# A change to a kernel

A Trainium2 kernel in raw Bass. Each change is traced through the code before it is run; then its result is given, and at the end why.

## The inputs

From the reference program:

~~~python
kernel_name = 'mk_macaron_d1_jaxref_r8_d6e7a3'
_drawn_inputs = setup_inputs
def setup_inputs(seed: int=0):
    np.random.seed(seed)
    _w = jnp.asarray
    def _L0_attn_setup():
        import jax, jax.numpy as jnp
        import numpy as np
        C = 128
        H = 16
        K = 2
        B, N = (4, 512)
        def _heads(t):
            shp = t.shape
            d = shp[-1] // H
            t = t.reshape(shp[:-1] + (H, d))
            return jnp.swapaxes(t, -2, -3)
        key = jax.random.key(seed)
        ks_ = jax.random.split(key, 12)
        s = 1.0 / np.sqrt(C)
        inp = {'x': jax.random.normal(ks_[0], (B, N, C), dtype=jnp.float32), 'Wq': jax.random.normal(ks_[1], (C, C), dtype=jnp.float32) * s, 'bq': jnp.zeros((C,), dtype=jnp.float32), 'Wk': jax.random.normal(ks_[2], (K, C, C), dtype=jnp.float32) * s, 'bk': jnp.zeros((K, C), dtype=jnp.float32), 'Wv': jax.random.normal(ks_[3], (K, C, C), dtype=jnp.float32) * s, 'bv': jnp.zeros((K, C), dtype=jnp.float32), 'Wo': jax.random.normal(ks_[4], (C, C), dtype=jnp.float32) * s, 'bo': jnp.zeros((C,), dtype=jnp.float32), 'ln_g': jnp.ones((C,), dtype=jnp.float32), 'ln_b': jnp.zeros((C,), dtype=jnp.float32)}
        return inp
    _L0_attn_in = _L0_attn_setup()
    def _L0_ffn_setup():
        import jax, jax.numpy as jnp
        import numpy as np
        B, T, DIM = (2, 256, 128)
        H, DH, E, K = (16, 64, 8, 2)
        key = jax.random.key(seed)
        ks = jax.random.split(key, 7)
        s = 0.02
        return {'x': jax.random.normal(ks[0], (B, T, DIM), jnp.float32), 'Wq': jax.random.normal(ks[1], (H, DH, DIM), jnp.float32) * s, 'Wk': jax.random.normal(ks[2], (H, DH, DIM), jnp.float32) * s, 'Wv': jax.random.normal(ks[3], (E, DH, DIM), jnp.float32) * s, 'Ws': jax.random.normal(ks[4], (H, E, DIM), jnp.float32) * s, 'Wd': jax.random.normal(ks[5], (H, E, DIM), jnp.float32) * s, 'Wo': jax.random.normal(ks[6], (E, DIM, DH), jnp.float32) * s}
    _L0_ffn_in = _L0_ffn_setup()
    _d = {'L0_attn_x': _L0_attn_in['x'], 'L0_attn_Wq': _L0_attn_in['Wq'], 'L0_attn_bq': _L0_attn_in['bq'], 'L0_attn_Wk': _L0_attn_in['Wk'], 'L0_attn_bk': _L0_attn_in['bk'], 'L0_attn_Wv': _L0_attn_in['Wv'], 'L0_attn_bv': _L0_attn_in['bv'], 'L0_attn_Wo': _L0_attn_in['Wo'], 'L0_attn_bo': _L0_attn_in['bo'], 'L0_attn_ln_g': _L0_attn_in['ln_g'], 'L0_attn_ln_b': _L0_attn_in['ln_b'], 'L0_ffn_Wq': _L0_ffn_in['Wq'], 'L0_ffn_Wk': _L0_ffn_in['Wk'], 'L0_ffn_Wv': _L0_ffn_in['Wv'], 'L0_ffn_Ws': _L0_ffn_in['Ws'], 'L0_ffn_Wd': _L0_ffn_in['Wd'], 'L0_ffn_Wo': _L0_ffn_in['Wo']}
    _x0 = _d['L0_attn_x']
    _d['L0_attn_x'] = jax.random.normal(jax.random.fold_in(jax.random.key(seed), 1), (32, 256, 128), dtype=_x0.dtype)
    del _x0
    return _d
def setup_inputs(seed=0):
    import zlib
    import numpy as np
    out = dict(_drawn_inputs(seed))
    spreads = {'L0_attn_bq': (0.0, 0.1),
     'L0_attn_bk': (0.0, 0.614),
     'L0_attn_bv': (0.0, 0.597),
     'L0_attn_bo': (0.0, 0.1),
     'L0_attn_ln_g': (1.0, 0.2),
     'L0_attn_ln_b': (0.0, 0.1)}
    factors = {'L0_ffn_Wq': 8.0,
     'L0_ffn_Wk': 8.0,
     'L0_ffn_Wv': 4.11,
     'L0_ffn_Ws': 5.856,
     'L0_ffn_Wd': 6.32,
     'L0_ffn_Wo': 4.148}
    for name, (base, spread) in spreads.items():
        noise = np.random.default_rng([zlib.crc32(name.encode()), seed]).standard_normal(out[name].shape)
        drawn = base * np.exp(spread * noise) if base else spread * noise
        out[name] = jnp.asarray(drawn.astype(out[name].dtype))
    for name, factor in factors.items():
        out[name] = (out[name] * factor).astype(out[name].dtype)
    return out
~~~

## The kernel

This version passes the check below. Parts that the changes do not touch are left out, as marked.

~~~python
from contextlib import ExitStack
import concourse.bass as bass
from concourse import mybir
F32 = mybir.dt.float32
F32R = mybir.dt.float32r
BF16 = mybir.dt.bfloat16
ALU = mybir.AluOpType
ACT = mybir.ActivationFunctionType
AX_X = mybir.AxisListType.X
P = 128
EPS = 1e-5
BANKS = 4
XRING = 10
LOWEST = -3.0e38
LEAD = 7
PICKS = 13
SHARES = 4
MASKS = 4
def macaron_kernel(nc, x, WqT, WkT, WvT, WgT, WoT, aWq, aWkv, aWo, b_q, b_kv, b_k, b_o, ln_g, ln_b,
                   ident_d, diagv_d, diago_d, ramp_d, heads_d, out):
    NSEQ, T, C = x.shape
    NT = T // P
    E, DH = WoT.shape[1], WoT.shape[0]
    H = WqT.shape[1] // DH
    QSCALE = float(DH) ** -0.5
    SSCALE = (1.0 / 512.0) ** 2
    assert C == P and 2 * DH == P and T == 2 * P and H == 16 and E == 8 and NSEQ >= LEAD
    ctx = ExitStack()
    with ctx:
        def sb(name, shape, dtype=F32):
            return ctx.enter_context(nc.sbuf_tensor(name, shape, dtype))
        def semaphore(name):
            return ctx.enter_context(nc.semaphore(name))
        def dram(name, shape):
            return nc.dram_tensor(name, shape, F32, kind="Internal").ap()
# ... lines 36 to 41 left out
        wq = sb("wq", [P, 2, H * DH], F32R)
        wk = sb("wk", [P, 2, H * DH], F32R)
        wv = sb("wv", [P, 2, E * DH], F32R)
        wg = sb("wg", [P, 2, H * 2 * E], F32R)
# ... lines 46 to 55 left out
        power = sb("power", [P, NT])
        X = sb("X", [P, XRING, NT, C])
        XN = sb("XN", [P, NT, C])
        XT = sb("XT", [P, 3, 2, T], F32R)
        STAT = sb("STAT", [P, 3, NT, 6])
        MV = sb("MV", [P, 3, NT, 2])
        RSTD = sb("RSTD", [P, 3, NT])
        QK = sb("QK", [P, 2, 2, T])
        NMAX = sb("NMAX", [P, 2, 2, NT])
        PB = sb("PB", [P, 2, 2, NT, T])
        PT = sb("PT", [P, 4, NT, T])
        SUM = sb("SUM", [P, 2, NT, H])
        V = sb("V", [P, 2, H, NT, DH])
        GS = sb("GS", [P, 2 * H * NT, E])
        GM = sb("GM", [P, 2 * H * NT, E])
        EQ = sb("EQ", [P, 2 * H * NT, E], BF16)
        FW = sb("FW", [P, 2 * H * NT, E], BF16)
        F1 = sb("F1", [P, 2 * H * NT, E], BF16)
        F2 = sb("F2", [P, 2 * H * NT, E], BF16)
        MAXV = sb("MAXV", [P, 2, 2 * H * NT])
        MAXR = sb("MAXR", [P, 2 * H * NT], BF16)
        SG = sb("SG", [P, 2, H * NT])
        T1 = sb("T1", [P, H * NT, E])
        T2 = sb("T2", [P, H * NT, E])
        MIX = sb("MIX", [P, E, NT, H])
        MASK = sb("MASK", [P, MASKS, H * NT, E], BF16)
        RSUM = sb("RSUM", [P, H * NT])
        MASKR = sb("MASKR", [P, H, NT, E])
        PJ = sb("PJ", [P, E, NT, DH])
        PR = sb("PR", [P, 8, NT * DH])
        MT = sb("MT", [P, 8, NT * H])
        BT = sb("BT", [P, 16, 8, H])
        VM = sb("VM", [P, 2, 4, 2, NT * DH])
        AO = sb("AO", [P, 2, 4 * NT * DH])
        AR = sb("AR", [P, 16, NT * DH])
        MASKT = sb("MASKT", [P, 16, NT * E])
        MB = sb("MB", [P, 32, E, 8])
        OT = sb("OT", [P, E, P])
        AXN = sb("AXN", [P, NT, C + 1])
        AXT = sb("AXT", [P, T])
        GRAM = sb("GRAM", [P, C + 1])
        GK = sb("GK", [P, 2 * C])
        KSUM = sb("KSUM", [P, 2])
        SV = sb("SV", [P, 2, C])
        S0 = sb("S0", [P, C])
        ST = sb("ST", [P, C])
        AQ = sb("AQ", [P, T])
        AA = sb("AA", [P, NT, C])
        AAN = sb("AAN", [P, NT, C])
        AAT = sb("AAT", [P, T])
# ... lines 106 to 110 left out
        psS = ctx.enter_context(nc.psum_tensor("psS", [P, 2, 2, NT, T], F32))
        psT = ctx.enter_context(nc.psum_tensor("psT", [P, BANKS, 512], F32))
# ... lines 113 to 121 left out
        NPASS = len(order)
        total = 4 * NPASS
        QUARTERS = range(-12, total + 6)
        nth = {}
# ... lines 126 to 128 left out
        attn_pass = {a: p for p, a in nth.items()}
        def runs(p):
            return 0 <= p < NPASS
        def attends(p):
            return runs(p) and order[p][1]
        def works(n):
            return 0 <= n < total
        def items_of(n):
# ... lines 137 to 145 left out
                items.append(("product", n - 1))
            if r == 2 and runs(p - 1):
                items += [("expand", p - 1, b) for b in range(2)]
            if works(n + 1):
                items += [("qk", 2 * n + 2), ("qk", 2 * n + 3)]
            if r == 0:
                if runs(p + 2):
# ... lines 153 to 159 left out
                    items.append(("expert", p + 2, 1))
                if attends(p - 3):
                    items.append(("attn_out", p - 3))
            if r == 2:
                if runs(p + 3):
                    items.append(("xturn", p + 3))
                if attends(p - 2):
                    items += [("attn_x", p - 2), ("attn_gram", p - 2)]
            if r == 3:
                if runs(p + 3):
                    items.append(("gates", p + 3))
# ... lines 171 to 181 left out
        s_const = semaphore("s_const")
        s_late = semaphore("s_late")
        s_x = [semaphore(f"s_x{i}") for i in range(XRING)]
        s_out = [semaphore(f"s_out{i}") for i in range(XRING)]
        s_full = [semaphore(f"s_full{i}") for i in range(BANKS)]
        s_free = [semaphore(f"s_free{i}") for i in range(BANKS)]
        s_value = [semaphore(f"s_value{i}") for i in range(2)]
        s_vw = [semaphore(f"s_vw{i}") for i in range(2)]
        s_aow = [semaphore(f"s_aow{i}") for i in range(2)]
        s_bt = [semaphore(f"s_bt{i}") for i in range(2)]
        s_mb = [semaphore(f"s_mb{i}") for i in range(2)]
        (s_whi, s_split, s_resid, s_power, s_score, s_max, s_exp, s_stat, s_rstd, s_xn, s_xhi,
         s_pick, s_share, s_sig, s_mixw, s_mt, s_pjw, s_pr, s_rsum, s_maskr, s_maskw, s_maskt, s_ar,
         s_astat, s_arstd, s_axn, s_bstat, s_brstd, s_bxn, s_st0, s_ksum, s_one, s_xa) = (semaphore(name) for name in (
             "s_whi", "s_split", "s_resid", "s_power", "s_score", "s_max", "s_exp", "s_stat", "s_rstd", "s_xn", "s_xhi",
             "s_pick", "s_share", "s_sig", "s_mixw", "s_mt", "s_pjw", "s_pr", "s_rsum", "s_maskr", "s_maskw", "s_maskt", "s_ar",
             "s_astat", "s_arstd", "s_axn", "s_bstat", "s_brstd", "s_bxn", "s_st0", "s_ksum", "s_one", "s_xa"))
        def bank(*item):
            return psT[:, place[item] % BANKS, :]
        def wait_full(eng, *item):
            if item in place:
                eng.wait_ge(s_full[place[item] % BANKS], place[item] // BANKS + 1)
        def wait_freed(eng, *item):
            if item in place:
                eng.wait_ge(s_free[place[item] % BANKS], place[item] // BANKS + 1)
        def wait_vacant(eng, *item):
            if place[item] >= BANKS:
                eng.wait_ge(s_free[place[item] % BANKS], place[item] // BANKS)
        def full(*item):
            return s_full[place[item] % BANKS]
        def freed(*item):
            return s_free[place[item] % BANKS]
        def wait_x(eng, p):
            s, first = order[p]
            if first:
                eng.wait_ge(s_x[s % XRING], 16 * (s // XRING + 1))
            else:
                eng.wait_ge(s_xa, s + 1)
        def x_of(p):
            return X[:, order[p][0] % XRING]
        def x_rows(t, s):
            return t[s].rearrange("(p n) c -> p (n c)", n=NT)
# ... lines 224 to 238 left out
            def store_values(q, half):
                for a in range(2):
                    wait_freed(eng, "values", q, half, a)
                eng.dma_start(Vd[q % 2].rearrange("(k q x) -> q k x", q=P, x=NT * DH)[:, 8 * half:8 * half + 8, :],
                              VM[:, half].rearrange("p g a x -> p (g a) x")).then_inc(s_vw[half], 16)
            def load_values(q, half):
                rows = slice(64 * half, 64 * half + 64)
                eng.wait_ge(s_split, 4)
                eng.wait_ge(s_vw[half], 16 * (q + 1))
                wait_full(eng, "product", 4 * (q - 2) + 3)
                eng.dma_start(V[rows, q % 2].rearrange("p h n d -> p (h n d)"),
                              Vd[q % 2].rearrange("(p x) -> p x", p=P)[rows]).then_inc(s_value[q % 2], 16)
# ... lines 251 to 326 left out
        def tensor_program(eng):
            def scores(n, ab):
                wait_freed(eng, "qk", 2 * n + ab)
                if n >= 1:
                    eng.wait_ge(s_exp, 8 * (n - 1) + 4 * ab + 4)
                for it in range(NT):
                    for j in range(2):
                        own = slice(64 * j, 64 * j + 64)
                        last = eng.matmul(psS[:, ab, j, it, :], QK[own, ab, 0, it * P:(it + 1) * P], QK[own, ab, 1, :], start=True, stop=True)
                last.then_inc(s_score)
            def values(q, half):
                wait_vacant(eng, "values", q, half, 0)
                wait_vacant(eng, "values", q, half, 1)
                eng.wait_ge(s_bt[half], q + 1)
                eng.wait_ge(s_pr, 16 * (q + 1))
                for k in range(8):
                    for u in range(2):
                        for a in range(2):
                            rows = slice(64 * a, 64 * a + 64)
                            last = eng.matmul(bank("values", q, half, a)[64 * u:64 * u + 64, k * DH:(k + 1) * DH],
                                              BT[rows, 8 * half + k, 4 * u:4 * u + 4].rearrange("p t h -> p (t h)"),
                                              PR[rows, 4 * half + k // NT, k % NT * DH:(k % NT + 1) * DH], start=True, stop=True)
                            if k == 7 and u == 1:
                                last.then_inc(full("values", q, half, a))
# ... lines 351 to 361 left out
            def product(m):
# ... lines 363 to 366 left out
                M = bank("product", m)
# ... lines 368 to 376 left out
            def expand(q, b):
                wait_vacant(eng, "expand", q, b)
                if b == 0:
                    eng.wait_ge(s_ar, 16 * (q + 1))
                eng.wait_ge(s_mb[b], q + 1)
                for k in range(8):
                    for i in range(NT):
                        dst = bank("expand", q, b)[64 * i:64 * i + 64].rearrange("p (e k) -> p e k", e=E)
                        last = eng.matmul(dst[:, :, 8 * k:8 * k + 8], AR[:, 8 * b + k, i * DH:(i + 1) * DH], MB[:, 2 * (8 * b + k) + i, :, :],
                                          start=True, stop=True)
                last.then_inc(full("expand", q, b))
            def split_mm(dst, left, right):
                eng.matmul(dst, left(0), right(0), start=True, stop=False)
                eng.matmul(dst, left(0), right(1), start=False, stop=False)
                return eng.matmul(dst, left(1), right(0), start=False, stop=True)
            def project(m):
                q, i = divmod(m, 8)
                wait_vacant(eng, "qk", m)
                if i == 0:
                    eng.wait_ge(s_split, 4)
                    wait_freed(eng, "xturn", q)
                M = bank("qk", m)
                split_mm(M[:, 0:T], lambda c: wq[:, c, i * P:(i + 1) * P], lambda c: XT[:, q % 3, c, :])
                split_mm(M[:, T:2 * T], lambda c: wk[:, c, i * P:(i + 1) * P], lambda c: XT[:, q % 3, c, :]).then_inc(full("qk", m))
            def turn(n, t):
                ab, j = divmod(t, 2)
                wait_vacant(eng, "turn", n, t)
                eng.wait_ge(s_exp, 8 * n + 2 * t + 2)
                M = bank("turn", n, t)
                for it in range(NT):
                    for jt in range(NT):
                        last = eng.transpose(M[:, jt * T + it * P:jt * T + (it + 1) * P], PB[:, ab, j, it, jt * P:(jt + 1) * P], ident[:, :])
                last.then_inc(full("turn", n, t))
            def turn_rows(dst, source):
                eng.transpose(dst[:, 0:P], source[:, 0, :], ident[:, :])
                return eng.transpose(dst[:, P:2 * P], source[:, 1, :], ident[:, :])
            for n in QUARTERS:
# ... lines 414 to 425 left out
                if r == 2 and runs(p - 1):
                    expand(p - 1, 0)
                    expand(p - 1, 1)
                if works(n + 1):
                    project(2 * n + 2)
                    project(2 * n + 3)
                if r in (0, 1) and runs(p + 2):
                    q = p + 2
                    wait_vacant(eng, "expert", q, r)
                    split_mm(bank("expert", q, r), lambda c: XT[:, q % 3, c, r * P:(r + 1) * P], lambda c: wv[:, c, :]).then_inc(full("expert", q, r))
                if r == 0 and attends(p - 3):
                    q = p - 3
                    M = bank("attn_state", q)
                    wait_vacant(eng, "attn_state", q)
                    wait_freed(eng, "attn_keys", q)
                    for k in range(2):
                        last = eng.matmul(M[:, k * C:(k + 1) * C], GK[:, k * C:(k + 1) * C], awkv[:, (2 + k) * C:(3 + k) * C], start=True, stop=True)
                    last.then_inc(full("attn_state", q))
                    wait_vacant(eng, "attn_q", q)
                    wait_freed(eng, "attn_x", q)
                    eng.matmul(bank("attn_q", q)[:, 0:T], awq[:, :], AXT[:, :]).then_inc(full("attn_q", q))
                if r == 0 and attends(p - 4):
                    q = p - 4
                    M = bank("attn_w", q)
                    wait_vacant(eng, "attn_w", q)
                    wait_freed(eng, "attn_turn", q)
                    eng.matmul(M[:, 0:C], AAT[:, 0:P], awo[:, :])
                    eng.matmul(M[:, C:2 * C], AAT[:, P:2 * P], awo[:, :]).then_inc(full("attn_w", q))
                if r == 1 and attends(p - 3):
                    q = p - 3
                    M = bank("attn_out", q)
                    wait_vacant(eng, "attn_out", q)
                    wait_freed(eng, "attn_q", q)
                    eng.wait_ge(s_st0, 3 * nth[q] + 3)
                    eng.matmul(M[:, 0:C], AQ[:, 0:P], ST[:, :])
                    eng.matmul(M[:, C:2 * C], AQ[:, P:2 * P], ST[:, :]).then_inc(full("attn_out", q))
                if r == 2 and runs(p + 3):
                    q = p + 3
                    wait_vacant(eng, "xturn", q)
                    eng.wait_ge(s_const, 80)
                    eng.wait_ge(s_xn, 2 * q + 2)
                    turn_rows(bank("xturn", q), XN).then_inc(full("xturn", q))
                if r == 2 and attends(p - 2):
                    q = p - 2
                    wait_vacant(eng, "attn_x", q)
                    eng.wait_ge(s_axn, 2 * nth[q] + 2)
                    turn_rows(bank("attn_x", q), AXN[:, :, 0:C]).then_inc(full("attn_x", q))
                    wait_vacant(eng, "attn_gram", q)
                    eng.wait_ge(s_one, 1)
                    for t in range(NT):
                        last = eng.matmul(bank("attn_gram", q)[:, 0:C + 1], AXN[:, t, 0:C], AXN[:, t, :], start=t == 0, stop=t == NT - 1)
                    last.then_inc(full("attn_gram", q))
                if r == 3 and runs(p + 3):
                    q = p + 3
                    M = bank("gates", q)
                    wait_vacant(eng, "gates", q)
                    eng.wait_ge(s_split, 4)
                    wait_freed(eng, "xturn", q)
                    for it in range(NT):
                        last = split_mm(M[:, it * T:(it + 1) * T], lambda c: XT[:, q % 3, c, it * P:(it + 1) * P], lambda c: wg[:, c, :])
                    last.then_inc(full("gates", q))
                if r == 3 and attends(p - 3):
                    q = p - 3
                    wait_vacant(eng, "attn_turn", q)
                    eng.wait_ge(s_bxn, 2 * nth[q] + 2)
                    turn_rows(bank("attn_turn", q), AAN).then_inc(full("attn_turn", q))
                if r == 3 and attends(p - 2):
                    q = p - 2
                    M = bank("attn_keys", q)
                    eng.wait_ge(s_resid, 5)
                    wait_vacant(eng, "attn_keys", q)
                    wait_freed(eng, "attn_gram", q)
                    eng.matmul(M[:, 0:2 * C], GRAM[:, 0:C], awkv[:, 0:2 * C], start=True, stop=True)
# ... lines 499 to 505 left out
        def vector_program(eng):
            rows = 2 * H * NT
            shape = [P, rows, E]
            def largest(k, values):
                eng.tensor_reduce(MAXV[:, k, :], values, AX_X, ALU.max).then_inc(s_pick)
            def equal(k, values, at):
                eng.wait_ge(s_pick, at)
                eng.tensor_tensor(EQ[:, :, :], values, MAXV[:, k, :].unsqueeze(2).to_broadcast(shape), ALU.is_equal).then_inc(s_pick)
            def weigh(at):
                eng.wait_ge(s_pick, at)
                eng.tensor_tensor(FW[:, :, :], EQ[:, :, :], rampb[:, :].unsqueeze(1).to_broadcast(shape), ALU.mult).then_inc(s_pick)
            def highest(at):
                eng.wait_ge(s_pick, at)
                eng.tensor_reduce(MAXR[:, :], FW[:, :, :], AX_X, ALU.max).then_inc(s_pick)
            def first(chosen, at):
                eng.wait_ge(s_pick, at)
                eng.tensor_tensor(chosen, FW[:, :, :], MAXR[:, :].unsqueeze(2).to_broadcast(shape), ALU.is_equal).then_inc(s_pick)
            def statistics(s, base, k, source):
                for t in range(NT):
                    eng.bn_stats(STAT[:, k, t, :], source[:, t, :]).then_inc(s)
                for t in range(NT):
                    eng.wait_ge(s, base + t + 1)
                    eng.bn_aggr(MV[:, k, t, :], STAT[:, k, t, :]).then_inc(s)
# ... lines 529 to 538 left out
            for n in QUARTERS:
# ... lines 540 to 555 left out
                        eng.scalar_tensor_tensor(xs, bank("output", p - 2, it)[:, 0:C], 0.5, xs, ALU.mult, ALU.add).then_inc(freed("output", p - 2, it))
# ... lines 557 to 575 left out
                if works(n - 1):
                    m = n - 1
                    wait_full(eng, "product", m)
                    if m >= 2:
                        eng.wait_ge(s_aow[m % 2], 16 * (m // 2))
                    eng.tensor_copy(AO[:, m % 2, :], bank("product", m)).then_inc(freed("product", m))
                if r == 0 and runs(q):
                    wait_freed(eng, "gates", q)
                    largest(0, GS[:, :, :])
                    equal(0, GS[:, :, :], at + 1)
                if r == 1 and attends(p - 2):
                    wait_freed(eng, "output", p - 2, 0)
                    wait_freed(eng, "output", p - 2, 1)
                    statistics(s_astat, 4 * nth[p - 2], 1, x_of(p - 2))
                if r == 1 and runs(q):
                    eng.wait_ge(s_pick, at + 5)
                    eng.scalar_tensor_tensor(GM[:, :, :], F1[:, :, :], LOWEST, GS[:, :, :], ALU.mult, ALU.add).then_inc(s_pick)
                if r == 2 and runs(q):
                    equal(1, GM[:, :, :], at + 7)
                if r == 3 and runs(q):
                    eng.wait_ge(s_pick, at + 12)
                    eng.reciprocal(SG[:, :, :], SG[:, :, :]).then_inc(s_pick)
                if r == 0 and attends(p - 3):
                    M = bank("attn_state", p - 3)
                    wait_full(eng, "attn_state", p - 3)
                    a = nth[p - 3]
                    for k in range(2):
                        eng.wait_ge(s_ksum, a + 1)
                        step = eng.scalar_tensor_tensor(SV[:, k, :], bkv[:, (2 + k) * C:(3 + k) * C], KSUM[:, k:k + 1], M[:, k * C:(k + 1) * C], ALU.mult, ALU.add)
                        step.then_inc(s_st0 if k == 0 else freed("attn_state", p - 3))
                    eng.wait_ge(s_st0, 3 * a + 1)
                    eng.scalar_tensor_tensor(S0[:, :], SV[:, 0, :], SSCALE, headmask[:, :], ALU.mult, ALU.mult).then_inc(s_st0)
                    eng.wait_ge(s_st0, 3 * a + 2)
                    wait_freed(eng, "attn_state", p - 3)
                    eng.tensor_tensor(ST[:, :], SV[:, 1, :], S0[:, :], ALU.mult).then_inc(s_st0)
                if r == 0 and attends(p - 4):
                    xs = x_of(p - 4).rearrange("p n c -> p (n c)")
                    wait_full(eng, "attn_w", p - 4)
                    eng.tensor_tensor(xs, bank("attn_w", p - 4)[:, 0:NT * C], xs, ALU.add).then_inc(freed("attn_w", p - 4))
                if r == 2 and runs(p + 3):
                    dst = XT[:, (p + 3) % 3]
                    eng.wait_ge(s_xhi, p + 4)
                    eng.tensor_tensor(dst[:, 1, :], bank("xturn", p + 3)[:, 0:T], dst[:, 0, :].bitcast(F32), ALU.subtract).then_inc(freed("xturn", p + 3))
                if r == 0 and runs(q):
                    weigh(at + 2)
                if r == 2 and runs(q):
                    weigh(at + 8)
                if r == 3 and attends(p - 2):
                    M = bank("attn_keys", p - 2)
                    wait_full(eng, "attn_keys", p - 2)
                    if nth[p - 2] > 0:
                        wait_full(eng, "attn_state", attn_pass[nth[p - 2] - 1])
                    eng.scalar_tensor_tensor(KSUM[:, :], bk[:, :], float(T), M[:, 2 * C:2 * C + 2], ALU.mult, ALU.add).then_inc(s_ksum)
                    wait_freed(eng, "attn_gram", p - 2)
                    eng.scalar_tensor_tensor(GK[:, :], bkv[:, 0:2 * C], GRAM[:, C:C + 1], M[:, 0:2 * C], ALU.mult, ALU.add).then_inc(freed("attn_keys", p - 2))
                if works(n):
                    for t in (1, 3):
                        wait_full(eng, "turn", n, t)
                        wait_full(eng, "product", n - 1)
                        eng.tensor_copy(PT[:, t].rearrange("p n t -> p (n t)"), bank("turn", n, t)).then_inc(freed("turn", n, t))
        @block.scalar
        def scalar_program(eng):
            eng.dma_start(ident[:], ident_d).then_inc(s_const, 16)
            eng.dma_start(raw_k, WkT).then_inc(s_const, 16)
            eng.dma_start(raw_v, WvT).then_inc(s_const, 16)
            eng.wait_ge(s_const, 80)
            for weights, w in ((raw_g, wg), (raw_q, wq), (raw_k, wk), (raw_v, wv)):
                eng.activation(w[:, 0, :], weights, ACT.Copy, scale=QSCALE if w is wq else 1.0).then_inc(s_whi)
            def exponentials(n, ab):
                p, r = divmod(n, 4)
                eng.wait_ge(s_max, 2 * n + ab + 1)
                wait_full(eng, "turn", n - 1, 2 * ab + 1)
                if r == 0 and ab == 0 and p >= 2:
                    eng.wait_ge(s_maskr, p - 1)
                for j in range(2):
                    for it in range(NT):
                        head = 4 * r + 2 * ab + j
                        eng.activation(PB[:, ab, j, it, :], psS[:, ab, j, it, :], ACT.Exp, bias=NMAX[:, ab, j, it:it + 1],
                                       accum_out=SUM[:, p % 2, it, head:head + 1]).then_inc(s_exp)
            def copy_values(q, half):
                if q >= 1:
                    eng.wait_ge(s_vw[half], 16 * q)
                for a in range(2):
                    wait_full(eng, "values", q, half, a)
                    eng.activation(VM[:, half, :, a, :], bank("values", q, half, a).rearrange("p (g x) -> p g x", g=4), ACT.Copy).then_inc(freed("values", q, half, a))
            for n in QUARTERS:
                p, r = divmod(n, 4)
# ... lines 663 to 671 left out
                    copy_values(p + 1, 0)
                if r == 3 and runs(p + 1):
                    copy_values(p + 1, 1)
                if works(n):
                    exponentials(n, 1)
                if r == 2 and runs(p - 1):
                    for b in range(2):
                        wait_full(eng, "expand", p - 1, b)
                        wait_full(eng, "output", p - 2, 0)
                        wait_full(eng, "output", p - 2, 1)
                        eng.activation(OT[:, :, 64 * b:64 * b + 64], bank("expand", p - 1, b).rearrange("p (e k) -> p e k", e=E), ACT.Copy).then_inc(freed("expand", p - 1, b))
                if works(n + 1):
                    for ab in range(2):
                        m = 2 * n + 2 + ab
                        wait_full(eng, "qk", m)
                        if n >= 0:
                            eng.wait_ge(s_score, 2 * n + ab + 1)
                        eng.activation(QK[:, ab, :, :].rearrange("p k t -> p (k t)"), bank("qk", m), ACT.Copy).then_inc(freed("qk", m))
                if r in (0, 1) and runs(p + 2):
                    q = p + 2
                    wait_full(eng, "expert", q, r)
                    if q >= 1:
                        eng.wait_ge(s_pjw, 16 * q)
                    eng.activation(PJ[:, :, r, :], bank("expert", q, r).rearrange("p (e d) -> p e d", e=E), ACT.Copy).then_inc(freed("expert", q, r))
                if r == 0 and attends(p - 3):
                    q = p - 3
                    wait_full(eng, "attn_q", q)
                    if nth[q] > 0:
                        wait_full(eng, "attn_out", attn_pass[nth[q] - 1])
                    eng.activation(AQ[:, :], bank("attn_q", q)[:, 0:T], ACT.Identity, bias=bq[:, 0:1]).then_inc(freed("attn_q", q))
                if r == 1 and attends(p - 3):
                    q = p - 3
                    wait_full(eng, "attn_out", q)
                    if nth[q] > 0:
                        eng.wait_ge(s_bxn, 2 * nth[q])
                    eng.activation(AA[:, :, :].rearrange("p n c -> p (n c)"), bank("attn_out", q)[:, 0:NT * C], ACT.Copy).then_inc(freed("attn_out", q))
                if r == 2 and runs(p + 3):
                    q = p + 3
                    wait_full(eng, "xturn", q)
                    if q >= 3:
                        wait_full(eng, "qk", 8 * (q - 3) + 7)
                        wait_full(eng, "expert", q - 3, 1)
                    eng.activation(XT[:, q % 3, 0, :], bank("xturn", q)[:, 0:T], ACT.Copy).then_inc(s_xhi)
                if r == 2 and attends(p - 2):
                    q = p - 2
                    wait_full(eng, "attn_x", q)
                    if nth[q] > 0:
                        wait_full(eng, "attn_q", attn_pass[nth[q] - 1])
                    eng.activation(AXT[:, :], bank("attn_x", q)[:, 0:T], ACT.Copy).then_inc(freed("attn_x", q))
                    wait_full(eng, "attn_gram", q)
                    if nth[q] > 0:
                        wait_full(eng, "attn_keys", attn_pass[nth[q] - 1])
                        wait_freed(eng, "attn_keys", attn_pass[nth[q] - 1])
                    eng.activation(GRAM[:, :], bank("attn_gram", q)[:, 0:C + 1], ACT.Copy).then_inc(freed("attn_gram", q))
                if r == 3 and runs(p + 3):
                    q = p + 3
                    wait_full(eng, "gates", q)
                    if q >= 1:
                        eng.wait_ge(s_pick, PICKS * (q - 1) + 6)
                    eng.activation(GS[:, :, :].rearrange("p r e -> p (r e)"), bank("gates", q), ACT.Copy).then_inc(freed("gates", q))
                if r == 3 and attends(p - 3):
                    q = p - 3
                    wait_full(eng, "attn_turn", q)
                    if nth[q] > 0:
                        wait_full(eng, "attn_w", attn_pass[nth[q] - 1])
                    eng.activation(AAT[:, :], bank("attn_turn", q)[:, 0:T], ACT.Identity, bias=lnb[:, 0:1], scale=lng[:, 0:1]).then_inc(freed("attn_turn", q))
                if works(n):
                    for t in (0, 2):
                        wait_full(eng, "turn", n, t)
                        wait_full(eng, "product", n - 1)
                        eng.activation(PT[:, t].rearrange("p n t -> p (n t)"), bank("turn", n, t), ACT.Copy).then_inc(freed("turn", n, t))
        @block.gpsimd
        def pool_program(eng):
            def normalise(s_from, base, s_mid, s_done, k, dst, source):
                eng.wait_ge(s_from, base + 4)
                eng.tensor_scalar(RSTD[:, k, :], MV[:, k, :, 1], EPS, None, ALU.add).then_inc(s_mid)
                eng.wait_ge(s_mid, base // 2 + 1)
                eng.tensor_tensor(RSTD[:, k, :], RSTD[:, k, :], power[:, :], ALU.pow).then_inc(s_mid)
                eng.wait_ge(s_mid, base // 2 + 2)
                for t in range(NT):
                    eng.tensor_scalar(dst[:, t, 0:C], source[:, t, :], MV[:, k, t, 0:1], RSTD[:, k, t:t + 1],
                                      ALU.subtract, ALU.mult).then_inc(s_done)
            def spread_mix(q, half):
                eng.wait_ge(s_mt, 16 * (q + 1))
                for a in range(2):
                    wait_full(eng, "values", q - 1, half, a)
                eng.tensor_tensor(BT[:, 8 * half:8 * half + 8], MT[:, 4 * half:4 * half + 4, :].rearrange("p g (n h) -> p (g n) h", n=NT).unsqueeze(2).to_broadcast([P, 8, 8, H]),
                                  diagv[:, :, :].unsqueeze(1).to_broadcast([P, 8, 8, H]), ALU.mult).then_inc(s_bt[half])
            def spread_mask(q, b):
                eng.wait_ge(s_maskt, 16 * (q + 1))
                wait_full(eng, "expand", q - 1, b)
                eng.tensor_tensor(MB[:, 16 * b:16 * b + 16].rearrange("p k e t -> p (k e) t"),
                                  MASKT[:, 8 * b:8 * b + 8, :].rearrange("p g x -> p (g x)").unsqueeze(2).to_broadcast([P, 16 * E, 8]),
                                  diago[:, :].unsqueeze(1).to_broadcast([P, 16 * E, 8]), ALU.mult).then_inc(s_mb[b])
            def of(t, kind):
                return t[:, :, :].rearrange("p (r k) e -> p k r e", k=2)[:, kind]
# ... lines 768 to 781 left out
            def scaled_mask(q):
                eng.wait_ge(s_rsum, q + 1)
                eng.wait_ge(s_share, SHARES * q + 1)
                if q >= 1:
                    eng.wait_ge(s_maskw, 16 * q)
                eng.tensor_tensor(MASKR[:, :, :, :].rearrange("p h n e -> p n h e"),
                                  MASK[:, q % MASKS].rearrange("p (n h) e -> p n h e", n=NT),
                                  RSUM[:, :].rearrange("p (n h) -> p n h", n=NT).unsqueeze(3).to_broadcast([P, NT, H, E]),
                                  ALU.mult).then_inc(s_maskr)
# ... lines 791 to 824 left out
def kernel(**inputs):
# ... lines 826 to 833 left out
    head = 8
# ... lines 835 to 860 left out
    args = [nc.dram_tensor(f"in_{k}", v.shape, mybir.dt.from_np(v.dtype), kind="ExternalInput").ap()
            for k, v in arrays.items()]
    out = nc.dram_tensor("out", x.shape, F32, kind="ExternalOutput").ap()
# ... lines 864 to 867 left out
~~~

## The check

Each version is built for the chip and then run in the instruction-level simulator with its race detector on. The run must end, and the outputs must be finite and agree with the reference within bounds. A version can fail by a data race, a semaphore race, a deadlock, NaN or inf, wrong values, a read of memory that it has not written, or a refusal by the build. The simulator fills memory that was never written with NaN and refuses most reads of bytes that still belong to an earlier tile.

## Change 1, to the kernel above

~~~diff
--- before.py
+++ after.py
@@ -56,11 +56,11 @@
         power = sb("power", [P, NT])
         X = sb("X", [P, XRING, NT, C])
         XN = sb("XN", [P, NT, C])
-        XT = sb("XT", [P, 3, 2, T], F32R)
+        XT = sb("XT", [P, 4, 2, T], F32R)
         STAT = sb("STAT", [P, 3, NT, 6])
         MV = sb("MV", [P, 3, NT, 2])
         RSTD = sb("RSTD", [P, 3, NT])
-        QK = sb("QK", [P, 2, 2, T])
+        QK = sb("QK", [P, 2, 2, 2, T], F32R)
         NMAX = sb("NMAX", [P, 2, 2, NT])
         PB = sb("PB", [P, 2, 2, NT, T])
         PT = sb("PT", [P, 4, NT, T])
@@ -146,6 +146,11 @@
                 items.append(("product", n - 1))
             if r == 2 and runs(p - 1):
                 items += [("expand", p - 1, b) for b in range(2)]
+            if r == 2:
+                if runs(p + 3):
+                    items.append(("xturn", p + 3))
+                if attends(p - 2):
+                    items += [("attn_x", p - 2), ("attn_gram", p - 2)]
             if works(n + 1):
                 items += [("qk", 2 * n + 2), ("qk", 2 * n + 3)]
             if r == 0:
@@ -160,11 +165,6 @@
                     items.append(("expert", p + 2, 1))
                 if attends(p - 3):
                     items.append(("attn_out", p - 3))
-            if r == 2:
-                if runs(p + 3):
-                    items.append(("xturn", p + 3))
-                if attends(p - 2):
-                    items += [("attn_x", p - 2), ("attn_gram", p - 2)]
             if r == 3:
                 if runs(p + 3):
                     items.append(("gates", p + 3))
@@ -192,10 +192,10 @@
         s_mb = [semaphore(f"s_mb{i}") for i in range(2)]
         (s_whi, s_split, s_resid, s_power, s_score, s_max, s_exp, s_stat, s_rstd, s_xn, s_xhi,
          s_pick, s_share, s_sig, s_mixw, s_mt, s_pjw, s_pr, s_rsum, s_maskr, s_maskw, s_maskt, s_ar,
-         s_astat, s_arstd, s_axn, s_bstat, s_brstd, s_bxn, s_st0, s_ksum, s_one, s_xa) = (semaphore(name) for name in (
+         s_astat, s_arstd, s_axn, s_bstat, s_brstd, s_bxn, s_qhi, s_st0, s_ksum, s_one, s_xa) = (semaphore(name) for name in (
              "s_whi", "s_split", "s_resid", "s_power", "s_score", "s_max", "s_exp", "s_stat", "s_rstd", "s_xn", "s_xhi",
              "s_pick", "s_share", "s_sig", "s_mixw", "s_mt", "s_pjw", "s_pr", "s_rsum", "s_maskr", "s_maskw", "s_maskt", "s_ar",
-             "s_astat", "s_arstd", "s_axn", "s_bstat", "s_brstd", "s_bxn", "s_st0", "s_ksum", "s_one", "s_xa"))
+             "s_astat", "s_arstd", "s_axn", "s_bstat", "s_brstd", "s_bxn", "s_qhi", "s_st0", "s_ksum", "s_one", "s_xa"))
         def bank(*item):
             return psT[:, place[item] % BANKS, :]
         def wait_full(eng, *item):
@@ -330,9 +330,11 @@
                 if n >= 1:
                     eng.wait_ge(s_exp, 8 * (n - 1) + 4 * ab + 4)
                 for it in range(NT):
-                    for j in range(2):
-                        own = slice(64 * j, 64 * j + 64)
-                        last = eng.matmul(psS[:, ab, j, it, :], QK[own, ab, 0, it * P:(it + 1) * P], QK[own, ab, 1, :], start=True, stop=True)
+                    for term, (cq, ck) in enumerate(((0, 0), (0, 1), (1, 0))):
+                        for j in range(2):
+                            own = slice(64 * j, 64 * j + 64)
+                            last = eng.matmul(psS[:, ab, j, it, :], QK[own, cq, ab, 0, it * P:(it + 1) * P], QK[own, ck, ab, 1, :],
+                                              start=term == 0, stop=term == 2)
                 last.then_inc(s_score)
             def values(q, half):
                 wait_vacant(eng, "values", q, half, 0)
@@ -396,8 +398,8 @@
                     eng.wait_ge(s_split, 4)
                     wait_freed(eng, "xturn", q)
                 M = bank("qk", m)
-                split_mm(M[:, 0:T], lambda c: wq[:, c, i * P:(i + 1) * P], lambda c: XT[:, q % 3, c, :])
-                split_mm(M[:, T:2 * T], lambda c: wk[:, c, i * P:(i + 1) * P], lambda c: XT[:, q % 3, c, :]).then_inc(full("qk", m))
+                split_mm(M[:, 0:T], lambda c: wq[:, c, i * P:(i + 1) * P], lambda c: XT[:, q % 4, c, :])
+                split_mm(M[:, T:2 * T], lambda c: wk[:, c, i * P:(i + 1) * P], lambda c: XT[:, q % 4, c, :]).then_inc(full("qk", m))
             def turn(n, t):
                 ab, j = divmod(t, 2)
                 wait_vacant(eng, "turn", n, t)
@@ -426,13 +428,29 @@
                 if r == 2 and runs(p - 1):
                     expand(p - 1, 0)
                     expand(p - 1, 1)
+                if r == 2 and runs(p + 3):
+                    q = p + 3
+                    wait_vacant(eng, "xturn", q)
+                    eng.wait_ge(s_const, 80)
+                    eng.wait_ge(s_xn, 2 * q + 2)
+                    turn_rows(bank("xturn", q), XN).then_inc(full("xturn", q))
+                if r == 2 and attends(p - 2):
+                    q = p - 2
+                    wait_vacant(eng, "attn_x", q)
+                    eng.wait_ge(s_axn, 2 * nth[q] + 2)
+                    turn_rows(bank("attn_x", q), AXN[:, :, 0:C]).then_inc(full("attn_x", q))
+                    wait_vacant(eng, "attn_gram", q)
+                    eng.wait_ge(s_one, 1)
+                    for t in range(NT):
+                        last = eng.matmul(bank("attn_gram", q)[:, 0:C + 1], AXN[:, t, 0:C], AXN[:, t, :], start=t == 0, stop=t == NT - 1)
+                    last.then_inc(full("attn_gram", q))
                 if works(n + 1):
                     project(2 * n + 2)
                     project(2 * n + 3)
                 if r in (0, 1) and runs(p + 2):
                     q = p + 2
                     wait_vacant(eng, "expert", q, r)
-                    split_mm(bank("expert", q, r), lambda c: XT[:, q % 3, c, r * P:(r + 1) * P], lambda c: wv[:, c, :]).then_inc(full("expert", q, r))
+                    split_mm(bank("expert", q, r), lambda c: XT[:, q % 4, c, r * P:(r + 1) * P], lambda c: wv[:, c, :]).then_inc(full("expert", q, r))
                 if r == 0 and attends(p - 3):
                     q = p - 3
                     M = bank("attn_state", q)
@@ -459,22 +477,6 @@
                     eng.wait_ge(s_st0, 3 * nth[q] + 3)
                     eng.matmul(M[:, 0:C], AQ[:, 0:P], ST[:, :])
                     eng.matmul(M[:, C:2 * C], AQ[:, P:2 * P], ST[:, :]).then_inc(full("attn_out", q))
-                if r == 2 and runs(p + 3):
-                    q = p + 3
-                    wait_vacant(eng, "xturn", q)
-                    eng.wait_ge(s_const, 80)
-                    eng.wait_ge(s_xn, 2 * q + 2)
-                    turn_rows(bank("xturn", q), XN).then_inc(full("xturn", q))
-                if r == 2 and attends(p - 2):
-                    q = p - 2
-                    wait_vacant(eng, "attn_x", q)
-                    eng.wait_ge(s_axn, 2 * nth[q] + 2)
-                    turn_rows(bank("attn_x", q), AXN[:, :, 0:C]).then_inc(full("attn_x", q))
-                    wait_vacant(eng, "attn_gram", q)
-                    eng.wait_ge(s_one, 1)
-                    for t in range(NT):
-                        last = eng.matmul(bank("attn_gram", q)[:, 0:C + 1], AXN[:, t, 0:C], AXN[:, t, :], start=t == 0, stop=t == NT - 1)
-                    last.then_inc(full("attn_gram", q))
                 if r == 3 and runs(p + 3):
                     q = p + 3
                     M = bank("gates", q)
@@ -482,7 +484,7 @@
                     eng.wait_ge(s_split, 4)
                     wait_freed(eng, "xturn", q)
                     for it in range(NT):
-                        last = split_mm(M[:, it * T:(it + 1) * T], lambda c: XT[:, q % 3, c, it * P:(it + 1) * P], lambda c: wg[:, c, :])
+                        last = split_mm(M[:, it * T:(it + 1) * T], lambda c: XT[:, q % 4, c, it * P:(it + 1) * P], lambda c: wg[:, c, :])
                     last.then_inc(full("gates", q))
                 if r == 3 and attends(p - 3):
                     q = p - 3
@@ -582,16 +584,32 @@
                 if r == 0 and runs(q):
                     wait_freed(eng, "gates", q)
                     largest(0, GS[:, :, :])
-                    equal(0, GS[:, :, :], at + 1)
                 if r == 1 and attends(p - 2):
                     wait_freed(eng, "output", p - 2, 0)
                     wait_freed(eng, "output", p - 2, 1)
                     statistics(s_astat, 4 * nth[p - 2], 1, x_of(p - 2))
+                if r == 2 and runs(p - 1):
+                    for b in range(2):
+                        wait_full(eng, "expand", p - 1, b)
+                        wait_full(eng, "output", p - 2, 0)
+                        wait_full(eng, "output", p - 2, 1)
+                        eng.tensor_copy(OT[:, :, 64 * b:64 * b + 64], bank("expand", p - 1, b).rearrange("p (e k) -> p e k", e=E)).then_inc(freed("expand", p - 1, b))
+                if r == 2 and runs(p + 3):
+                    dst = XT[:, (p + 3) % 4]
+                    eng.wait_ge(s_xhi, p + 4)
+                    eng.tensor_tensor(dst[:, 1, :], bank("xturn", p + 3)[:, 0:T], dst[:, 0, :].bitcast(F32), ALU.subtract).then_inc(freed("xturn", p + 3))
+                if r == 2 and runs(q):
+                    equal(1, GM[:, :, :], at + 7)
+                if works(n + 1):
+                    for ab in range(2):
+                        m = 2 * n + 2 + ab
+                        eng.wait_ge(s_qhi, m + 1)
+                        eng.tensor_tensor(QK[:, 1, ab], bank("qk", m).rearrange("p (k t) -> p k t", k=2), QK[:, 0, ab].bitcast(F32), ALU.subtract).then_inc(freed("qk", m))
+                if r == 0 and runs(q):
+                    equal(0, GS[:, :, :], at + 1)
                 if r == 1 and runs(q):
                     eng.wait_ge(s_pick, at + 5)
                     eng.scalar_tensor_tensor(GM[:, :, :], F1[:, :, :], LOWEST, GS[:, :, :], ALU.mult, ALU.add).then_inc(s_pick)
-                if r == 2 and runs(q):
-                    equal(1, GM[:, :, :], at + 7)
                 if r == 3 and runs(q):
                     eng.wait_ge(s_pick, at + 12)
                     eng.reciprocal(SG[:, :, :], SG[:, :, :]).then_inc(s_pick)
@@ -612,10 +630,6 @@
                     xs = x_of(p - 4).rearrange("p n c -> p (n c)")
                     wait_full(eng, "attn_w", p - 4)
                     eng.tensor_tensor(xs, bank("attn_w", p - 4)[:, 0:NT * C], xs, ALU.add).then_inc(freed("attn_w", p - 4))
-                if r == 2 and runs(p + 3):
-                    dst = XT[:, (p + 3) % 3]
-                    eng.wait_ge(s_xhi, p + 4)
-                    eng.tensor_tensor(dst[:, 1, :], bank("xturn", p + 3)[:, 0:T], dst[:, 0, :].bitcast(F32), ALU.subtract).then_inc(freed("xturn", p + 3))
                 if r == 0 and runs(q):
                     weigh(at + 2)
                 if r == 2 and runs(q):
@@ -629,7 +643,7 @@
                     wait_freed(eng, "attn_gram", p - 2)
                     eng.scalar_tensor_tensor(GK[:, :], bkv[:, 0:2 * C], GRAM[:, C:C + 1], M[:, 0:2 * C], ALU.mult, ALU.add).then_inc(freed("attn_keys", p - 2))
                 if works(n):
-                    for t in (1, 3):
+                    for t in (3,):
                         wait_full(eng, "turn", n, t)
                         wait_full(eng, "product", n - 1)
                         eng.tensor_copy(PT[:, t].rearrange("p n t -> p (n t)"), bank("turn", n, t)).then_inc(freed("turn", n, t))
@@ -641,17 +655,24 @@
             eng.wait_ge(s_const, 80)
             for weights, w in ((raw_g, wg), (raw_q, wq), (raw_k, wk), (raw_v, wv)):
                 eng.activation(w[:, 0, :], weights, ACT.Copy, scale=QSCALE if w is wq else 1.0).then_inc(s_whi)
-            def exponentials(n, ab):
+            def exponentials(n, ab, heads=(0, 1)):
                 p, r = divmod(n, 4)
                 eng.wait_ge(s_max, 2 * n + ab + 1)
-                wait_full(eng, "turn", n - 1, 2 * ab + 1)
-                if r == 0 and ab == 0 and p >= 2:
-                    eng.wait_ge(s_maskr, p - 1)
-                for j in range(2):
+                for j in heads:
+                    t = 2 * ab + j
+                    wait_full(eng, "turn", n - 1, t)
+                    if r == 0 and t == 0 and p >= 2:
+                        eng.wait_ge(s_rsum, p - 1)
                     for it in range(NT):
-                        head = 4 * r + 2 * ab + j
                         eng.activation(PB[:, ab, j, it, :], psS[:, ab, j, it, :], ACT.Exp, bias=NMAX[:, ab, j, it:it + 1],
-                                       accum_out=SUM[:, p % 2, it, head:head + 1]).then_inc(s_exp)
+                                       accum_out=SUM[:, p % 2, it, 4 * r + t:4 * r + t + 1]).then_inc(s_exp)
+            def rounded(n):
+                for ab in range(2):
+                    m = 2 * n + 2 + ab
+                    wait_full(eng, "qk", m)
+                    if n >= 0:
+                        eng.wait_ge(s_score, 2 * n + ab + 1)
+                    eng.activation(QK[:, 0, ab, :, :], bank("qk", m).rearrange("p (k t) -> p k t", k=2), ACT.Copy).then_inc(s_qhi)
             def copy_values(q, half):
                 if q >= 1:
                     eng.wait_ge(s_vw[half], 16 * q)
@@ -672,21 +693,36 @@
                     copy_values(p + 1, 0)
                 if r == 3 and runs(p + 1):
                     copy_values(p + 1, 1)
-                if works(n):
-                    exponentials(n, 1)
-                if r == 2 and runs(p - 1):
-                    for b in range(2):
-                        wait_full(eng, "expand", p - 1, b)
-                        wait_full(eng, "output", p - 2, 0)
-                        wait_full(eng, "output", p - 2, 1)
-                        eng.activation(OT[:, :, 64 * b:64 * b + 64], bank("expand", p - 1, b).rearrange("p (e k) -> p e k", e=E), ACT.Copy).then_inc(freed("expand", p - 1, b))
-                if works(n + 1):
-                    for ab in range(2):
-                        m = 2 * n + 2 + ab
-                        wait_full(eng, "qk", m)
-                        if n >= 0:
-                            eng.wait_ge(s_score, 2 * n + ab + 1)
-                        eng.activation(QK[:, ab, :, :].rearrange("p k t -> p (k t)"), bank("qk", m), ACT.Copy).then_inc(freed("qk", m))
+                if r in (0, 3):
+                    if works(n):
+                        exponentials(n, 1, (0,))
+                    if works(n + 1):
+                        rounded(n)
+                    if works(n):
+                        exponentials(n, 1, (1,))
+                else:
+                    if works(n):
+                        exponentials(n, 1)
+                if r == 2 and runs(p + 3):
+                    q = p + 3
+                    wait_full(eng, "xturn", q)
+                    if q >= 4:
+                        wait_full(eng, "qk", 8 * (q - 4) + 7)
+                        wait_full(eng, "expert", q - 4, 1)
+                    eng.activation(XT[:, q % 4, 0, :], bank("xturn", q)[:, 0:T], ACT.Copy).then_inc(s_xhi)
+                if r == 2 and attends(p - 2):
+                    q = p - 2
+                    wait_full(eng, "attn_x", q)
+                    if nth[q] > 0:
+                        wait_full(eng, "attn_q", attn_pass[nth[q] - 1])
+                    eng.activation(AXT[:, :], bank("attn_x", q)[:, 0:T], ACT.Copy).then_inc(freed("attn_x", q))
+                    wait_full(eng, "attn_gram", q)
+                    if nth[q] > 0:
+                        wait_full(eng, "attn_keys", attn_pass[nth[q] - 1])
+                        wait_freed(eng, "attn_keys", attn_pass[nth[q] - 1])
+                    eng.activation(GRAM[:, :], bank("attn_gram", q)[:, 0:C + 1], ACT.Copy).then_inc(freed("attn_gram", q))
+                if r in (1, 2) and works(n + 1):
+                    rounded(n)
                 if r in (0, 1) and runs(p + 2):
                     q = p + 2
                     wait_full(eng, "expert", q, r)
@@ -705,24 +741,6 @@
                     if nth[q] > 0:
                         eng.wait_ge(s_bxn, 2 * nth[q])
                     eng.activation(AA[:, :, :].rearrange("p n c -> p (n c)"), bank("attn_out", q)[:, 0:NT * C], ACT.Copy).then_inc(freed("attn_out", q))
-                if r == 2 and runs(p + 3):
-                    q = p + 3
-                    wait_full(eng, "xturn", q)
-                    if q >= 3:
-                        wait_full(eng, "qk", 8 * (q - 3) + 7)
-                        wait_full(eng, "expert", q - 3, 1)
-                    eng.activation(XT[:, q % 3, 0, :], bank("xturn", q)[:, 0:T], ACT.Copy).then_inc(s_xhi)
-                if r == 2 and attends(p - 2):
-                    q = p - 2
-                    wait_full(eng, "attn_x", q)
-                    if nth[q] > 0:
-                        wait_full(eng, "attn_q", attn_pass[nth[q] - 1])
-                    eng.activation(AXT[:, :], bank("attn_x", q)[:, 0:T], ACT.Copy).then_inc(freed("attn_x", q))
-                    wait_full(eng, "attn_gram", q)
-                    if nth[q] > 0:
-                        wait_full(eng, "attn_keys", attn_pass[nth[q] - 1])
-                        wait_freed(eng, "attn_keys", attn_pass[nth[q] - 1])
-                    eng.activation(GRAM[:, :], bank("attn_gram", q)[:, 0:C + 1], ACT.Copy).then_inc(freed("attn_gram", q))
                 if r == 3 and runs(p + 3):
                     q = p + 3
                     wait_full(eng, "gates", q)
@@ -736,7 +754,7 @@
                         wait_full(eng, "attn_w", attn_pass[nth[q] - 1])
                     eng.activation(AAT[:, :], bank("attn_turn", q)[:, 0:T], ACT.Identity, bias=lnb[:, 0:1], scale=lng[:, 0:1]).then_inc(freed("attn_turn", q))
                 if works(n):
-                    for t in (0, 2):
+                    for t in (0, 1, 2):
                         wait_full(eng, "turn", n, t)
                         wait_full(eng, "product", n - 1)
                         eng.activation(PT[:, t].rearrange("p n t -> p (n t)"), bank("turn", n, t), ACT.Copy).then_inc(freed("turn", n, t))
~~~

### Trace

1. The hunks in order.
 - XT becomes a ring of 4. QK becomes F32R `[P, 2, 2, 2, T]`, with the new axis for high part and residue.
 - `items_of` moves xturn, attn_x and attn_gram ahead of qk.
 - A new semaphore `s_qhi` is added.
 - `scores` runs three accumulating terms per (it, j).
 - `project`, expert and gates index `q % 4`.
 - The tensor queue moves the xturn/attn_x/attn_gram block before `project`.
 - The vector queue delays `equal(0)`. It takes over the expand copy to OT, moves the XT residue and `equal(1)`, gains the QK residue and drops turn 1.
 - The scalar queue splits `exponentials` by head, swaps `s_maskr` for `s_rsum`, adds `rounded`, moves the xturn/attn_x/gram copies and copies turns 0, 1, 2.

2. Space. XT grows from 6144 to 8192 bytes per partition and QK from 4096 to 8192, 6 KiB more in all. The printed tensors sum to about 159.8 KB. The unprinted constants cannot be totalled, but some 48 KiB remain below the 208 KiB that the Trainium skill's SBUF page gives as usable. No space fault shows.

3. Do the three terms in `scores` spoil each other's accumulation? psS[:, ab, j] is 2·256·4 = 2048 bytes, one bank per (ab, j).
 - For it=0 the order is term 0 j=0 (start), term 0 j=1 (start, other bank), term 1 both, term 2 both (stop).
 - Only then does it=1 start in the same bank. The Trainium skill's PSUM page says a start clears bits over the bank and not data, so the finished it=0 half keeps its sums.
 - At no moment are two groups open in one bank. The row tiles j=0 and j=1 write different banks, so the row-tile collision does not arise.
 - The sum is hi·hi + hi·lo + lo·hi, the same split as `split_mm`, so accuracy should hold.

4. Operand legality. QK[own, c, ab, 0, …] is 64 partitions by 128, and the moving part is 64 by 256, both F32R. The vector residue takes one PSUM input and one SBUF input, all `[P, 2, 256]`, into an F32R output, the same form as the XT residue. The expand copy reads PSUM and writes SBUF, which VectorE may do. The Trainium skill does not say anything against F32R on 64 rows.

5. QK hazards. For m = 2n+2+ab, scalar waits `s_score` ≥ 2n+ab+1 before writing the high part, so scores(n, ab) has read both old parts.
 - Did vector finish reading the old high part? scores(n, ab) waited `wait_freed(eng, "qk", 2 * n + ab)`, which the vector residue increments. That is ordered.
 - Vector waits `s_qhi` ≥ m+1. Counts: n=-1 gives m=0,1 → 1,2; n=0 gives m=2,3 → 3,4. They match, one increment each from one engine.
 - Its write of the low part follows `s_score` through `s_qhi`. Both parts are complete when freed("qk", m) fires, since scalar's part precedes it. Scalar and vector read the bank one after the other.

6. XT ring. For q = p+3, scalar waits qk 8(q-4)+7 and expert (q-4, 1). With p=1, q=4: qk 7 is projected at n=2, and the copy runs at n=6; expert (0,1) comes at n=-7. Gates(0) precedes qk 7 on the tensor queue, whose matmuls finish in order. A ring of 3 would wait here for qk 8p+7, projected later in the same quarter; the ring of 4 removes that cycle. The low part follows `s_xhi`. Every printed reader uses `% 4`.

7. Does the bank order match the issue order? In r=2 the items go product, expand 0, expand 1, xturn, attn_x, attn_gram, qk, qk; the tensor queue issues the same. Taking the bank distance of 4: attn_gram needs expand 0 freed, the first qk needs expand 1, and the second qk needs xturn.
 - Vector frees the expands before waiting on `s_xhi`. Scalar's xturn copy comes after `exponentials(n, 1)`, which needs `s_max`; the maxima are not in the printed vector tail, so they lie earlier.
 - Vector then frees xturn, the tensor queue projects, scalar's `rounded` follows its attn_gram copy, and vector's residue comes after.
 - No wait points forward. When attention does not run the distances shift, but each earlier item is still freed earlier on each queue.

8. r=0 and r=3: scalar runs `rounded(n)` between heads 2 and 3. It needs project(2n+3), whose predecessors are product(n-1) and older items, freed without head 3's exponentials. Turn(n, 3) is after project in the tensor queue's printed position and waits 8n+8, reached later. In r=0, attn_q and attn_w need the two qk banks, which vector frees before its attn_state work. This closes too.

9. New cross-engine dependence: project in r=2 now waits behind `s_xn` and `s_axn`. The statistics behind `s_axn` are in r=1 of vector, a quarter earlier. The pool queue's order is left out. A cycle would need the pool to wait, before normalising, on work that comes only behind that block, for example a late pick; nothing printed does so.

10. Picks. In r=0: `largest`, `equal(0)`, `weigh(at + 2)` keep their order. In r=2: `equal(1)` then `weigh(at + 8)` keep theirs. No other printed pick lies between, so the counts hold.

11. OT. Vector waits output (p-2, 0) and (p-2, 1) full before overwriting, as scalar did, and signals the same `freed("expand", …)`. The reading `output` is left out; a wait through freed covers either engine.

12. Head split. PB[:, ab, j] is read by turn 2·ab+j, and `wait_full(eng, "turn", n - 1, t)` names exactly that. `s_exp` still rises 8 per quarter in t order. PT[:, 1] moves to scalar with its wait on product(n-1) and its freed increment.

13. `s_maskr` replaced by `s_rsum` ≥ p-1. What needs protection is SUM[p % 2], last used by pass p-2; its reciprocal into RSUM signals `s_rsum`. The writer of RSUM is left out. Could RSUM's overwrite have leaned on the old scalar wait? The chain through scores could have ordered scaled_mask(q-1) before it only if RSUM(q) comes at r≥1 of the next pass. The unseen writer either waits `s_maskr` itself or does not; no printed line shows a fault.

14. Weighing. No certain fault appears. The riskiest new access is the two-engine write of QK, closed by `eng.wait_ge(s_qhi, m + 1)` together with scores' `wait_freed` on qk. The residual risks are the RSUM ordering in step 13, as a possible race, and the pool order in step 9, as a possible deadlock. The forecast is a pass.

Verdict before the run: it passes the check (chance of passing: 82 in 100).

### Result

The version passed the check. It also gave the right result on a Trainium2 chip.

## Why change 1 passed

A near version deadlocked:

~~~text
DeadlockException: Deadlock detected!
simulate(): machine quiescent with 22 timeline(s) still parked — deadlock:
  core 0 I-219: parked on SemWait { wait: SyncWait { sync_type: semaphore, id: 123, ant_name: Some("s_full1"), wait_mode: sem_ge_imm, wait_value: Some(31), wait_reg: None }, receive_overhead_ns: 0 }
  core 0 I-41334: parked on SemWait { wait: SyncWait { sync_type: semaphore, id: 150, ant_name: Some("s_xhi"), wait_mode: sem_ge_imm, wait_value: Some(6), wait_reg: None }, receive_overhead_ns: 7 }
[cut]
~~~

From that version to this one (the hunks that bear on the fault; 4 others are left out):

~~~diff
--- before.py
+++ after.py
@@ -57,5 +57,5 @@
         X = sb("X", [P, XRING, NT, C])
         XN = sb("XN", [P, NT, C])
-        XT = sb("XT", [P, 3, 2, T], F32R)
+        XT = sb("XT", [P, 4, 2, T], F32R)
         STAT = sb("STAT", [P, 3, NT, 6])
         MV = sb("MV", [P, 3, NT, 2])
@@ -707,8 +707,8 @@
                     q = p + 3
                     wait_full(eng, "xturn", q)
-                    if q >= 3:
-                        wait_full(eng, "qk", 8 * (q - 3) + 7)
-                        wait_full(eng, "expert", q - 3, 1)
-                    eng.activation(XT[:, q % 3, 0, :], bank("xturn", q)[:, 0:T], ACT.Copy).then_inc(s_xhi)
+                    if q >= 4:
+                        wait_full(eng, "qk", 8 * (q - 4) + 7)
+                        wait_full(eng, "expert", q - 4, 1)
+                    eng.activation(XT[:, q % 4, 0, :], bank("xturn", q)[:, 0:T], ACT.Copy).then_inc(s_xhi)
                 if r == 2 and attends(p - 2):
                     q = p - 2
~~~

The riskiest place is the `xturn` copy now placed before the quarter's projections. In `r == 2`, n = 4p+2, so `project(2 * n + 3)` makes qk 8p+7. With q = p+3, the near version's scalar queue waited on `8 * (q - 3) + 7` = 8p+7 before its `s_xhi` increment. The items `xturn`, `attn_x`, `attn_gram`, `qk`, `qk` put qk 8p+7 four places after `xturn`, in the same bank. Its `wait_vacant` therefore needs `xturn` freed by the vector queue, which waits on `s_xhi`: a cycle through three engines.

The message fits. `s_xhi` ≥ 6 is `p + 4` at p = 2, the first pass where `attends(p - 2)` can hold, so the first with the distance of four. I-41334 is likely that vector wait. The message names no engine, and whose wait I-219 on `s_full1` is cannot be told: 31 cannot be recounted because `items_of` is partly left out.

With `XT` of four slots the wait is `8 * (q - 4) + 7` = 8p-1, projected at n = 4p-2, one pass earlier. In the earlier kernel three slots sufficed because tensor and scalar both handled `xturn` after the quarter's qk work. The deciding rule comes from the code: a slot's reuse wait must not name work that itself needs what the blocked copy releases. The chip run was right too.

The trace in hindsight. The forecast was right. Step 6 decided it: it found the wait on qk 8p+7 under three slots and its removal by four; step 7 gave the bank distance that closes the cycle.

Step 2 is false in "some 48 KiB remain": the printed tensors sum to 159,764 bytes, and about 208 KiB is about 212,800, leaving about 53,000 bytes, about 52 KiB before unprinted constants. Step 8 is false in "the tensor queue's printed position": only the definition of `turn` is printed, its call is not.

Step 7's place for the maxima, step 9's pool order and step 13's writer of `RSUM` rested on left-out lines. The run settles that no deadlock or reported race arises there in the simulator.

To carry over. When a ring's refill is moved ahead of other work in the same quarter, recompute which item its reuse wait names and check that this item is issued earlier and does not need the refill's own PSUM bank. If it does, give the ring another slot or keep the refill behind that work.
